# Moving the per-expert output bias from a vector add into the tensor engine's accumulation, with a three-part bf16 bias table and re-timed final-layernorm steps

A Trainium2 kernel in raw Bass, reviewed for correctness before it was run.

## The reference

~~~python
import numpy as np
import jax
import jax.numpy as jnp
def _softmax(x, axis=-1):
    return jax.nn.softmax(x, axis=axis)
def _gelu(x):
    return jax.nn.gelu(x, approximate=True)
def _silu(x):
    return jax.nn.silu(x)
def _sigmoid(x):
    return jax.nn.sigmoid(x)
def _layernorm(x, axis=-1, eps=1e-05):
    m = jnp.mean(x, axis=axis, keepdims=True)
    v = jnp.var(x, axis=axis, keepdims=True)
    return (x - m) / jnp.sqrt(v + eps)
def _scatter_add(tgt, idx, src, axis=0):
    return tgt.at[idx].add(src)
def _segment_sum(src, seg, n):
    return jax.ops.segment_sum(src, seg, n)
kernel_name = 'mk_adj_ffn_d1_adj_r2_a7053f'
def setup_inputs(seed: int=0):
    np.random.seed(seed)
    _w = jnp.asarray
    def _rec_inputs():
        import jax
        import jax.numpy as jnp
        _gk = jax.random.key(seed)
        x = -0.0005207 + 1.001 * jax.random.normal(jax.random.fold_in(_gk, 1), (16, 512, 128), jnp.float32)
        _a = jax.random.bernoulli(jax.random.fold_in(_gk, 2), 0.0078125, (16, 512, 512))
        adj = _a.astype(jnp.int32)
        return (x, adj)
    x, adj = _rec_inputs()
    def _L0_gnn_setup():
        import jax, jax.numpy as jnp
        import numpy as np
        B, N, F_IN, F_OUT = (1, 4096, 128, 128)
        ALPHA = 0.2
        NEG_INF = -9000000000000000.0
        key = jax.random.key(seed)
        ks = jax.random.split(key, 8)
        feat = jax.random.normal(ks[0], (B, N, F_IN), dtype=jnp.float32)
        adj = jax.random.randint(ks[1], (B, N, N), 0, 2, dtype=jnp.int32)
        s = 1.414 * (6.0 / (F_IN + F_OUT)) ** 0.5
        W = jax.random.uniform(ks[2], (F_IN, F_OUT), minval=-s, maxval=s, dtype=jnp.float32)
        a_1 = jax.random.normal(ks[3], (F_OUT, 1), dtype=jnp.float32) * 0.1
        a_2 = jax.random.normal(ks[4], (F_OUT, 1), dtype=jnp.float32) * 0.1
        a_12 = jax.random.normal(ks[5], (F_OUT, F_OUT), dtype=jnp.float32) * (1.0 / F_OUT ** 0.5)
        W_1 = jax.random.uniform(ks[6], (F_IN, F_OUT), minval=-s, maxval=s, dtype=jnp.float32)
        W_2 = jax.random.uniform(ks[7], (F_IN, F_OUT), minval=-s, maxval=s, dtype=jnp.float32)
        return {'feat': feat, 'adj': adj, 'W': W, 'a_1': a_1, 'a_2': a_2, 'a_12': a_12, 'W_1': W_1, 'W_2': W_2}
    _L0_gnn_all = _L0_gnn_setup()
    _L0_gnn_in = {k: v for k, v in _L0_gnn_all.items() if k in ('W', 'a_1', 'a_2', 'a_12', 'W_1', 'W_2')}
    del _L0_gnn_all
    def _L0_ffn_setup():
        import jax, jax.numpy as jnp
        import numpy as np
        B, S, H, F, E, K = (8, 2048, 128, 256, 16, 2)
        EPS = 1e-05
        key = jax.random.key(seed)
        ks = jax.random.split(key, 9)
        sc = 0.02
        return {'x': jax.random.normal(ks[0], (B, S, H), dtype=jnp.float32), 'gate_w': jax.random.normal(ks[1], (H, E), dtype=jnp.float32) * sc, 'gate_b': jnp.zeros((E,), dtype=jnp.float32), 'w1': jax.random.normal(ks[2], (E, H, F), dtype=jnp.float32) * sc, 'b1': jnp.zeros((E, F), dtype=jnp.float32), 'w2': jax.random.normal(ks[3], (E, F, H), dtype=jnp.float32) * sc, 'b2': jnp.zeros((E, H), dtype=jnp.float32), 'gamma': jnp.ones((H,), dtype=jnp.float32), 'beta': jnp.zeros((H,), dtype=jnp.float32)}
    _L0_ffn_all = _L0_ffn_setup()
    _L0_ffn_in = {k: v for k, v in _L0_ffn_all.items() if k in ('gate_w', 'gate_b', 'w1', 'b1', 'w2', 'b2', 'gamma', 'beta')}
    del _L0_ffn_all
    return {'x': x, 'adj': adj, 'L0_gnn_W': _L0_gnn_in['W'], 'L0_gnn_a_1': _L0_gnn_in['a_1'], 'L0_gnn_a_2': _L0_gnn_in['a_2'], 'L0_gnn_a_12': _L0_gnn_in['a_12'], 'L0_gnn_W_1': _L0_gnn_in['W_1'], 'L0_gnn_W_2': _L0_gnn_in['W_2'], 'L0_ffn_gate_w': _L0_ffn_in['gate_w'], 'L0_ffn_gate_b': _L0_ffn_in['gate_b'], 'L0_ffn_w1': _L0_ffn_in['w1'], 'L0_ffn_b1': _L0_ffn_in['b1'], 'L0_ffn_w2': _L0_ffn_in['w2'], 'L0_ffn_b2': _L0_ffn_in['b2'], 'L0_ffn_gamma': _L0_ffn_in['gamma'], 'L0_ffn_beta': _L0_ffn_in['beta']}
def reference(x, adj, L0_gnn_W, L0_gnn_a_1, L0_gnn_a_2, L0_gnn_a_12, L0_gnn_W_1, L0_gnn_W_2, L0_ffn_gate_w, L0_ffn_gate_b, L0_ffn_w1, L0_ffn_b1, L0_ffn_w2, L0_ffn_b2, L0_ffn_gamma, L0_ffn_beta):
    import jax
    import jax.numpy as jnp
    def _L0_gnn_ref(feat, adj, W, a_1, a_2, a_12, W_1, W_2):
        import jax, jax.numpy as jnp
        import numpy as np
        B, N, F_IN, F_OUT = (1, 4096, 128, 128)
        ALPHA = 0.2
        NEG_INF = -9000000000000000.0
        h = jnp.matmul(feat, W)
        Ax = jnp.matmul(h, a_1)
        Ay = jnp.matmul(h, a_2)
        A_xy = jnp.matmul(jnp.matmul(h, a_12), jnp.swapaxes(h, 1, 2))
        logits = jnp.swapaxes(Ax, 1, 2) + Ay + A_xy
        e = jax.nn.leaky_relu(logits, negative_slope=ALPHA)
        e = jnp.where(adj > 0, e, NEG_INF)
        attention = jax.nn.softmax(e, axis=-1)
        h_prime = jnp.matmul(attention, feat)
        h_out = jnp.matmul(feat, W_1) + jnp.matmul(h_prime, W_2)
        return jax.nn.elu(h_out)
    def _L0_ffn_ref(x, gate_w, gate_b, w1, b1, w2, b2, gamma, beta):
        import jax, jax.numpy as jnp
        import numpy as np
        B, S, H, F, E, K = (8, 2048, 128, 256, 16, 2)
        EPS = 1e-05
        gate_logits = x @ gate_w + gate_b
        topk_vals, topk_idx = jax.lax.top_k(gate_logits, K)
        topk_w = jax.nn.softmax(topk_vals, axis=-1)
        h = jax.nn.relu(jnp.einsum('bsh,ehf->bsef', x, w1) + b1)
        expert_out = jnp.einsum('bsef,efh->bseh', h, w2) + b2
        sel = jnp.take_along_axis(expert_out, topk_idx[:, :, :, None], axis=2)
        moe = jnp.sum(topk_w[..., None] * sel, axis=2)
        y = x + moe
        mu = jnp.mean(y, axis=-1, keepdims=True)
        var = jnp.var(y, axis=-1, keepdims=True)
        return (y - mu) / jnp.sqrt(var + EPS) * gamma + beta
    x = x + _L0_gnn_ref(_layernorm(x, axis=-1), adj, L0_gnn_W, L0_gnn_a_1, L0_gnn_a_2, L0_gnn_a_12, L0_gnn_W_1, L0_gnn_W_2)
    x = x + _L0_ffn_ref(_layernorm(x, axis=-1), L0_ffn_gate_w, L0_ffn_gate_b, L0_ffn_w1, L0_ffn_b1, L0_ffn_w2, L0_ffn_b2, L0_ffn_gamma, L0_ffn_beta)
    return x
_drawn_inputs = setup_inputs
def setup_inputs(seed=0):
    import zlib
    import numpy as np
    out = dict(_drawn_inputs(seed))
    spreads = {'L0_ffn_gate_b': (0.0, 0.334),
     'L0_ffn_b1': (0.0, 0.8),
     'L0_ffn_b2': (0.0, 0.308),
     'L0_ffn_gamma': (1.0, 0.2),
     'L0_ffn_beta': (0.0, 0.1)}
    factors = {'L0_gnn_a_2': 5.115, 'L0_ffn_w1': 4.955, 'L0_ffn_w2': 3.901}
    for name, (base, spread) in spreads.items():
        noise = np.random.default_rng([zlib.crc32(name.encode()), seed]).standard_normal(out[name].shape)
        drawn = base * np.exp(spread * noise) if base else spread * noise
        out[name] = jnp.asarray(drawn.astype(out[name].dtype))
    for name, factor in factors.items():
        out[name] = (out[name] * factor).astype(out[name].dtype)
    return out
~~~

## The kernel before

This version passed the check below.

Parts that the change does not touch are left out, as marked.

~~~python
from contextlib import ExitStack
import concourse.bass as bass
from concourse import mybir
F32 = mybir.dt.float32
BF16 = mybir.dt.bfloat16
I32 = mybir.dt.int32
U32 = mybir.dt.uint32
ALU = mybir.AluOpType
ACT = mybir.ActivationFunctionType
AX_X = mybir.AxisListType.X
P = 128
ALPHA = 0.2
NEG_INF = -9e15
EPS = 1e-5
FAR = 1 << 20
def graph_attention_and_routed_experts(nc, x, adj, W, a_1, a_2, a_12, W_1, W_2, gate_w, gate_b, w1, b1, w2, b2,
                                       gamma, beta, out):
    G, N, D = x.shape
    TPG = N // P
    TILES = G * TPG
    TOK = G * N
    E, _, F = w1.shape
    FC = F // P
    K = 2
    assert D == P and N == 512 and FC == 2 and E == 16
    META = 2
    ROW = D + META
    BIN = TOK + P
    PAD_ROW = E * BIN
    TU = 16
    XS = 16
    WS = 12
    NB = 8
    WF = 8
    XT = TOK * K // P + E
    NT = XT - 1
    XC = 2
    SEG = G * E
    XP = XT // XC
    assert XT % TU == 0
    TURNS = XT // TU
    YB = 6
    AB = 2
    VB = 4
    RB = 4
    bins = nc.dram_tensor("expert_bins", (PAD_ROW + P, ROW), F32, kind="Internal").ap()
    results = nc.dram_tensor("expert_results", (TOK * K, D), F32, kind="Internal").ap()
    with ExitStack() as ctx:
        def sb(name, shape, dt=F32):
            return ctx.enter_context(nc.sbuf_tensor(name, shape, dt))
        def sem(name):
            return ctx.enter_context(nc.semaphore(name))
        bank = [ctx.enter_context(nc.psum_tensor(f"bank{i}", [P, 512], F32)) for i in range(8)]
        ident = sb("ident", [P, P])
        ident_bf = sb("ident_bf", [P, P], BF16)
        ones_bf = sb("ones_bf", [P, P], BF16)
        before_bf = sb("before_bf", [P, P], BF16)
        expert_no = sb("expert_no", [P, E])
        bin_start = sb("bin_start", [P, E])
        tile_no = sb("tile_no", [P, XC])
# ... lines 61 to 67 left out
        WT = sb("WT", [P, D])
        a12T = sb("a12T", [P, D])
        C_sb = sb("C_sb", [P, D])
        M_sb = sb("M_sb", [P, D])
        u1 = sb("u1", [P, 1])
        u2 = sb("u2", [P, 1])
        M_rows = sb("M_rows", [P, 2])
        W21 = sb("W21", [P, 2 * D])
        gate_sb = sb("gate_sb", [P, E])
        gate_bias = sb("gate_bias", [P, E])
        w2_sb = sb("w2_sb", [P, E * FC * D])
        b1_rows = sb("b1_rows", [E * FC, P])
        b1_cols = sb("b1_cols", [P, E * FC])
        b2_all = sb("b2_all", [P, E * D])
        gamma_all = sb("gamma_all", [P, D])
        beta_all = sb("beta_all", [P, D])
        x_sb = sb("x_sb", [P, TILES, D])
        token2 = sb("token2", [P, K, TILES], U32)
        row_min = sb("row_min", [P, TPG])
        row_sum = sb("row_sum", [P, TILES])
        gap = sb("gap", [P, TPG])
        gate_tanh = sb("gate_tanh", [P, TPG])
        with ExitStack() as graph_only:
            adj_sb = graph_only.enter_context(nc.sbuf_tensor("adj_sb", [P, TPG, N], I32))
            no_edge = graph_only.enter_context(nc.sbuf_tensor("no_edge", [P, TPG, N], BF16))
            relu4 = graph_only.enter_context(nc.sbuf_tensor("relu4", [P, 2, N], F32))
            prob = graph_only.enter_context(nc.sbuf_tensor("prob", [P, TPG, N], F32))
# ... lines 95 to 124 left out
        PADC = 8
# ... lines 126 to 172 left out
        s_bin = [sem(f"rows_in_bins_{r}") for r in range(RB)]
        s_tab, s_tab_done, s_pad = sem("table_steps"), sem("table_made"), sem("padding_written")
        s_diag, s_spread = sem("table_diagonals_made"), sem("table_spread")
        s_padrow = sem("pad_tile_written")
        s_xg = [sem(f"tokens_loaded_{u}") for u in range(XS)]
        s_tx, s_xgt = sem("xgT_done"), sem("xgT_copied")
        s_mm1, s_hr = sem("hidden_done"), sem("hidden_relu_made")
        s_w1 = [sem(f"expert_w1_loaded_{u}") for u in range(WS)]
        s_mm2, s_y = sem("expert_out_done"), sem("expert_out_made")
        s_sc = [sem(f"results_scattered_{u}") for u in range(XS)]
        s_gap, s_gtanh, s_biased = sem("gap_made"), sem("gate_tanh_made"), sem("bias_added")
        s_yy = [sem(f"results_loaded_{u}") for u in range(YB)]
        s_fvar = sem("final_var_made")
        s_sum, s_fs, s_beta = sem("tokens_summed"), sem("final_stats"), sem("beta_added")
        s_centred, s_fmv, s_frs, s_fo = sem("final_centred"), sem("final_mean_var"), sem("final_rstd"), sem("final_made")
        s_root, s_newton = sem("final_root_made"), sem("final_rstd_steps")
        s_out = sem("out_stored")
        s_landed, s_yy_end = sem("graph_results_landed"), [sem(f"end_results_loaded_{u}") for u in range(2)]
        s_yy_late, s_half_out = sem("late_results_loaded"), sem("last_half_made")
        s_settled = {name: sem(f"waited_{name}") for name in ("Pool", "DVE")}
        def wait_for(eng, s, value):
            if not isinstance(value, int) or value > 0:
                eng.wait_ge(s, value)
        def settle(eng):
            eng.sem_inc(s_settled[eng.engine.name], 1)
        def tiles_of(array, k):
            return array[:, k * TPG:(k + 1) * TPG] if isinstance(k, int) else array[:, bass.ds(k * TPG, TPG)]
        def xg_of(k):
            return x_sb[:, k * TPG:(k + 1) * TPG, :] if isinstance(k, int) else x_sb[:, bass.ds(k * TPG, TPG), :]
        res_v = results.rearrange("(g i p k) d -> g p i (k d)", g=G, p=P, k=K)
        out_v = out.rearrange("g (i p) d -> g p i d", p=P)
# ... lines 204 to 206 left out
        def tile_at(array, k, i):
            t = k * TPG + i
            return array[:, bass.ds(t, 1)] if not isinstance(t, int) else array[:, t:t + 1]
        class Steps:
            def __init__(self, eng, s, turn, each, done=0):
                self.eng, self.s, self.turn, self.each, self.n = eng, s, turn, each, done
            def did(self, ins):
                ins.then_inc(self.s, 1)
                self.n += 1
            def wait(self):
                self.eng.wait_ge(self.s, self.turn * self.each + self.n)
            def end(self):
                assert self.n == self.each, (self.n, self.each)
        def turns(body, after=3):
# ... lines 221 to 225 left out
        def int_registers(eng, table, at, n, high):
# ... lines 227 to 231 left out
            return out, regs
        class TileNumbers:
            def __init__(self, eng, table, high):
                self.eng, self.table, self.high = eng, table, high
                self.held = {}
            def fetch(self, k):
                if k >= TURNS or k in self.held:
                    return
                old = self.held.pop(k - 2, None)
                if old is not None:
                    for r in old[1]:
                        self.eng.free_register(r)
                self.held[k] = int_registers(self.eng, self.table, k * TU, TU, self.high)
            def of(self, t):
                self.fetch(t // TU)
                return self.held[t // TU][0][t % TU]
            def ahead(self, t):
                if t % TU == TU // 2:
                    self.fetch(t // TU + 1)
        LAG = 3
        LOAD_AT, STATS_AT, CENTRE_AT, ROOT_AT, FINAL_AT = 38, 37, 38, 43, 42
        FETCH_AT, STORE_AT = 33, 50
        LOADED, STORED = (NT - 1 - LOAD_AT) // 8 + 1, (NT + LAG - 1 - STORE_AT) // 8 + 1
        def graph_at(t, first):
            return (t - first) // 8 if t >= first and (t - first) % 8 == 0 and (t - first) // 8 < G else None
        def not_finished(t):
            done = (t - E - 7) // 8 + 1 if t >= E + 7 else 0
            return (G - done) * TPG * P * K
        def xT_of(t):
            return bank[t % NB][:, 0:P]
        def hidden_of(t, c):
            return bank[t % NB][:, (1 + c) * P:(2 + c) * P]
        def out_psum(t):
            return bank[t % NB][:, 3 * P:3 * P + D]
        def sums_of(g):
            return acc[:, g % AB, :]
        def free_registers(eng, regs):
            for r in regs:
                eng.free_register(r)
        LATE = 5
        GATE_STEPS, SLOT_STEPS = 3, 2
        def bin_wait(eng, g):
            if g >= 0:
                eng.wait_ge(s_bin[g % RB], 16 * K * TPG * (g // RB + 1))
        def load_expert(eng, e, t):
            eng.dma_start(w1_cur[:, t % WS, :], w1[bass.ds(e, 1)].rearrange("a p f -> p (a f)")).then_inc(s_w1[t % WS], 16)
        block = ctx.enter_context(nc.Block())
        @block.sync
        def _(sp):
            x_v = x.rearrange("g (i p) d -> g p i d", p=P)
            adj_v = adj.rearrange("g (i p) j -> g p i j", p=P)
            def bcast(v, n):
                return v.rearrange("(a n) -> a n", a=1).to_broadcast((P, n))
            def load_x(g):
# ... lines 286 to 294 left out
            sp.dma_start(gate_sb[:, :], gate_w).then_inc(s_gate_w, 16)
            sp.dma_start(gate_bias[:, :], bcast(gate_b, E)).then_inc(s_gate_w, 16)
            load_x(2)
            for g in range(1, G):
                load_adj(g)
                if g + 2 < G:
                    load_x(g + 2)
                if g == 2:
                    sp.dma_start(b1_rows[:, :], b1.rearrange("e (c p) -> (e c) p", p=P)).then_inc(s_late, 16)
                    sp.dma_start(gamma_all[:, :], bcast(gamma, D)).then_inc(s_late, 16)
                    sp.dma_start(beta_all[:, :], bcast(beta, D)).then_inc(s_late, 16)
                if g == 3:
                    sp.dma_start(w2_sb[:, :].rearrange("p (a d) -> p a d", d=D),
                                 w2.rearrange("e (c p) d -> p (e c) d", p=P)).then_inc(s_late, 16)
                if g == 4:
                    sp.dma_start(b2_all[:, :], bcast(b2.rearrange("e d -> (e d)"), E * D)).then_inc(s_late, 16)
            sp.wait_ge(s_const, 1)
            sp.dma_start(bins[PAD_ROW:PAD_ROW + P, :], pad_rows[:, :]).then_inc(s_padrow, 16)
            sp.wait_ge(s_padrow, 16)
            sp.wait_ge(s_tab, 1)
            at, regs = int_registers(sp, base_i, 0, E // 2, PAD_ROW)
            for e in range(E // 2):
                sp.dma_start(bins[bass.ds(at[e], P), :], pad_rows[:, :]).then_inc(s_pad, 16)
            free_registers(sp, regs)
            sp.wait_ge(s_tab_done, 1)
            starts = TileNumbers(sp, first_row_i, PAD_ROW)
            experts = TileNumbers(sp, expert_i, E - 1)
            def load_w1(t):
                wait_for(sp, s_mm1, t - WS + 1)
                load_expert(sp, experts.of(t), t)
            starts.fetch(0)
            experts.fetch(0)
            def store(g):
                sp.wait_ge(s_fo, g + 1)
# ... lines 329 to 335 left out
            for t in range(NT):
                row = starts.of(t)
                wait_for(sp, s_sc[t % XS], 16 * (t // XS))
                sp.dma_start(xg[:, t % XS, :], bins[bass.ds(row, P), :]).then_inc(s_xg[t % XS], 16)
                if t >= WF:
                    load_w1(t)
# ... lines 342 to 346 left out
            for g in range(LOADED, G):
                for t in range(first, 8 * g + E + 7):
                    sp.wait_ge(s_sc[t % XS], 16 * (t // XS + 1))
                first = 8 * g + E + 7
                if g < G - 1:
# ... lines 352 to 365 left out
        def _(pool):
# ... lines 367 to 370 left out
            nc.gpsimd.memset(half[:, :], -0.5)
            nc.gpsimd.memset(pad_rows[:, :], 0.0).then_inc(s_early, 1)
            pool.wait_ge(s_early, 1)
            nc.gpsimd.memset(pad_rows[:, D:D + 1].bitcast(U32), FAR)
# ... lines 375 to 390 left out
            def rstds(o, n, made, done):
                pool.wait_ge(made, n)
                settle(pool)
                nc.gpsimd.tensor_scalar(var_eps[:, o:o + TPG], mv[:, o:o + TPG, 1:2].rearrange("p a b -> p (a b)"), EPS,
                                        None, ALU.add).then_inc(s_pow[o // TPG], 1)
                pool.wait_ge(s_pow[o // TPG], n)
                if o == 0:
                    wait_for(pool, s_feat, n - 1)
                nc.gpsimd.tensor_tensor(rstd[:, o:o + TPG], var_eps[:, o:o + TPG], half[:, o:o + TPG],
                                        ALU.pow).then_inc(done, 1)
            def scatter_row(g, i, j):
                r = g % RB
                nc.gpsimd.indirect_dma_start(bins, bass.IndirectOffsetOnAxis(ap=slots[:, r, i, j:j + 1], axis=0),
                                             row_out[:, r, j, i, :], None).then_inc(s_bin[r], 16)
            def after_masked(k, i):
                if has(k, 0):
                    pool.wait_ge(s_em, k * TPG + i + 1)
            def after_prob(k, n):
                if has(k, 0):
                    pool.wait_ge(s_exp, k * TPG + n)
            def body(k, b, h):
                if has(k, 4):
                    pool.wait_ge(s_slot, k - 3)
                    pool.wait_ge(s_row_out, k - 3)
                    settle(pool)
                    scatter_row(k - 4, 0, 0)
                    after_masked(k, 0)
                    scatter_row(k - 4, 0, 1)
                    after_prob(k, 1)
                    scatter_row(k - 4, 1, 0)
                    after_masked(k, 1)
                    scatter_row(k - 4, 1, 1)
                if has(k, -2):
                    rstds(0, k + 3, s_mv1, s_rs1)
# ... lines 425 to 436 left out
            def scatter_results(t):
                pool.wait_ge(s_y, t + 1)
                nc.gpsimd.indirect_dma_start(results[0:not_finished(t), :],
                                             bass.IndirectOffsetOnAxis(ap=xg[:, t % XS, D:D + 1].bitcast(U32), axis=0),
                                             y[:, t % XS, :], None, bounds_check=not_finished(t) - 1,
                                             oob_is_err=False).then_inc(s_sc[t % XS], 16)
            for t in range(NT):
                scatter_results(t)
        @block.scalar
        def _(act):
# ... lines 447 to 553 left out
            for e in range(E // 2):
                act.dma_start(bins[bass.ds(at[e], P), :], pad_rows[:, :]).then_inc(s_pad, 16)
            free_registers(act, regs)
            act.wait_ge(s_tab_done, 1)
            act.wait_ge(s_late, 16 * LATE)
            act.wait_ge(s_b1_cols, 1)
            experts = TileNumbers(act, expert_i, E - 1)
# ... lines 561 to 600 left out
        def _(pe):
# ... lines 602 to 608 left out
            mm(bank[1][:, D:D + 1], WT[:, :], a1_sb[:, :], start=True, stop=True)
            mm(bank[1][:, D + 1:D + 2], WT[:, :], a2_sb[:, :], start=True, stop=True).then_inc(s_wt, 1)
            pe.wait_ge(s_wt_sb, 3)
            mm(bank[2][:, 0:D], WT[:, :], C_sb[:, :], start=True, stop=True).then_inc(s_wt, 1)
            pe.wait_ge(s_gnn_w, 16 * 2)
            mm(bank[3][:, 0:2 * D], ones[:, :], W21[:, :], start=True, stop=True)
            pe.wait_ge(s_wt_sb, 5)
            mm(bank[1][:, 2 * D:2 * D + 1], ones[:, :], u1[:, :], start=True, stop=True).then_inc(s_wt, 1)
            pe.wait_ge(s_M, 3)
            mm(bank[0][:, 0:1], M_sb[:, :], ones[:, 0:1], start=True, stop=True).then_inc(s_wt, 1)
            def prob_transposes(g, i):
                pe.wait_ge(s_exp, g * TPG + i + 1)
# ... lines 621 to 625 left out
            def scores(k, b, i):
# ... lines 627 to 630 left out
                mm(bank[i % 2][:, :], ident_bf[:, :], no_edge[:, i, :], start=True, stop=False)
                mm(bank[i % 2][:, :], qT[:, b, i * P:(i + 1) * P], featT[:, b, :], start=False, stop=True).then_inc(s_s, 1)
            def values(g, b, i):
                if i == 0:
# ... lines 635 to 680 left out
            def queries(g, b):
                pe.wait_ge(s_ft_sb, g + 1)
                wait_for(pe, s_hv_sb, 2 * g)
                mm(bank[5][:, :], M_sb[:, :], featT[:, b, :], start=True, stop=True).then_inc(s_qt, 1)
            def body(k, b, h):
                if has(k, 1):
# ... lines 687 to 715 left out
                if has(k, 1):
                    values(k - 1, 1 - b, 2)
                    values(k - 1, 1 - b, 3)
            turns(body)
            pe.wait_ge(s_late, 16 * LATE)
            nc.tensor.transpose(bank[1][:, 0:E * FC], b1_rows[:, :], ident[0:E * FC, 0:E * FC]).then_inc(s_b1, 1)
            pe.wait_ge(s_diag, 1)
            for j in range(2):
                last = mm(bank[0][:, j * XT:(j + 1) * XT], ones[0:XP, :], diag[0:XP, j, :], start=True, stop=True)
            last.then_inc(s_spread, 1)
            pe.wait_ge(s_tab_done, 1)
            pe.wait_ge(s_b1_cols, 1)
            experts = TileNumbers(pe, expert_i, E - 1)
            def x_transpose(t):
                pe.wait_ge(s_xg[t % XS], 16 * (t // XS + 1))
                wait_for(pe, s_y, t - NB + 1)
                nc.tensor.transpose(xT_of(t), xg[:, t % XS, 0:D], ident[:, :]).then_inc(s_tx, 1)
            def first(t):
                pe.wait_ge(s_xgt, t + 1)
                pe.wait_ge(s_w1[t % WS], 16 * (t // WS + 1))
                for c in range(FC):
                    m1 = mm(hidden_of(t, c), w1_cur[:, t % WS, c * P:(c + 1) * P], xgT[:, t % NB, :], start=True, stop=True)
                m1.then_inc(s_mm1, 1)
            def second(t):
                e = experts.of(t)
                pe.wait_ge(s_hr, t + 1)
                for c in range(FC):
                    m2 = mm(out_psum(t), hidT[:, t % NB, c * P:(c + 1) * P],
                            w2_sb[:, bass.ds((e * FC + c) * D, D)], start=(c == 0), stop=(c == FC - 1))
                m2.then_inc(s_mm2, 1)
            for step in range(NT + 2 * LAG):
                if 0 <= step - 2 * LAG:
                    second(step - 2 * LAG)
                    experts.ahead(step - 2 * LAG)
                if 0 <= step - LAG < NT:
                    first(step - LAG)
                if step < NT:
                    x_transpose(step)
        @block.vector
        def _(dve):
            V = nc.vector
            def xt(k, i):
                t = k * TPG + i
                return x_sb[:, t, :] if isinstance(t, int) else x_sb[:, bass.ds(t, 1), :].rearrange("p a d -> p (a d)")
            def mask(k):
                dve.wait_ge(s_adj, 16 * (k + 1))
# ... lines 762 to 775 left out
            def scores(k, i):
# ... lines 777 to 779 left out
                V.tensor_tensor_reduce(prob[:, i, :], bank[i % 2][:, :], relu4[:, i % 2, :], -ALPHA, 3e38,
                                       ALU.add, ALU.min, row_min[:, i:i + 1]).then_inc(s_em, 1)
            def inverse_sums(g):
                dve.wait_ge(s_exp, (g + 1) * TPG)
# ... lines 784 to 792 left out
            def elu_sum(g):
# ... lines 794 to 797 left out
                dve.wait_ge(s_e, g + 1)
                zs.wait()
                zs.did(V.scalar_tensor_tensor(out=xg_of(g), in0=z_exp[:, :, :], scalar=1.0, in1=xg_of(g),
                                              op0=ALU.min, op1=ALU.add))
                zs.wait()
                zs.end()
            def feature_shift(g):
# ... lines 805 to 815 left out
            def query_weights():
                dve.wait_ge(s_wt_sb, 5)
                dve.wait_ge(s_wt, 3)
                V.tensor_reduce(M_rows[:, 0:1], bank[2][:, 0:D], AX_X, ALU.add).then_inc(s_M, 1)
                dve.wait_ge(s_M, 1)
                V.tensor_scalar(M_rows[:, 1:2], M_rows[:, 0:1], u2[:, 0:1], -1.0 / D, ALU.subtract, ALU.mult).then_inc(s_M, 1)
                dve.wait_ge(s_M, 2)
                V.tensor_scalar(M_sb[:, :], bank[2][:, 0:D], M_rows[:, 1:2], None, ALU.add).then_inc(s_M, 1)
            def query_bias():
                dve.wait_ge(s_wt, 4)
                V.scalar_tensor_tensor(out=u1[:, :], in0=bank[1][:, 2 * D:2 * D + 1], scalar=-1.0 / D, in1=u1[:, :],
                                       op0=ALU.mult, op1=ALU.add).then_inc(s_u1, 1)
                V.scalar_tensor_tensor(out=W21[:, :], in0=bank[3][:, 0:2 * D], scalar=-1.0 / D, in1=W21[:, :],
                                       op0=ALU.mult, op1=ALU.add).then_inc(s_W21, 1)
                dve.wait_ge(s_wt, 5)
                dve.wait_ge(s_u1, 1)
                V.tensor_tensor(u1[:, :], u1[:, :], bank[0][:, 0:1], ALU.subtract).then_inc(s_u1, 1)
            def first_stats(g):
                dve.wait_ge(s_x[g % 3], 16 * (g // 3 + 1))
                stats(g, 0, s_bn1, s_mv1)
            def body(k, b, h):
                if k == -2:
                    first_stats(0)
                    query_weights()
                    feature_shift(0)
                    query_bias()
                    return
                if k == -1:
                    mask(0)
                    first_stats(1)
                    return
                if has(k, 0):
                    scores(k, 0)
                if has(k, 2):
                    elu_parts(k - 2, b)
                if has(k, 0):
                    scores(k, 1)
                if k == 0:
                    feature_shift(1)
                if has(k, -2):
                    first_stats(k + 2)
                if has(k, 3):
                    gate(k - 3)
                if has(k, 2):
# ... lines 860 to 874 left out
            def gate(g):
# ... lines 876 to 879 left out
                s.did(V.tensor_tensor(logit[:, :, :], bank[7][:, E:E + TPG * E].rearrange("p (a e) -> p a e", a=TPG),
                                      gate_bias[:, :].rearrange("p (a e) -> p a e", a=1).to_broadcast((P, TPG, E)), ALU.add))
                s.wait()
                settle(dve)
                for i in range(TPG):
                    last = V.max(top[:, i, :], logit[:, i, :])
                s.did(last)
                s.wait()
                settle(dve)
                for i in range(TPG):
                    V.max_index(top_no[:, i, :], top[:, i, :], logit[:, i, :])
                wait_for(dve, s_gtanh, g)
                V.tensor_tensor(gap[:, :], top[:, :, 1:2].rearrange("p a b -> p (a b)"),
                                top[:, :, 0:1].rearrange("p a b -> p (a b)"), ALU.subtract).then_inc(s_gap, 1)
                dve.wait_ge(s_gap, g + 1)
                s.did(V.tensor_tensor(onehot[:, :, :].rearrange("p (a k) e -> p a k e", k=K),
                                      expert_no[:, :].rearrange("p (a k e) -> p a k e", a=1, k=1).to_broadcast((P, TPG, K, E)),
                                      top_no[:, :, 0:K].rearrange("p a (k e) -> p a k e", e=1).to_broadcast((P, TPG, K, E)),
                                      ALU.is_equal))
                s.wait()
                oh = onehot[:, :, :].rearrange("p (a k) e -> p a k e", k=K)
                V.tensor_tensor(member[:, :, :], oh[:, :, 0, :], oh[:, :, 1, :], ALU.add).then_inc(s_member, 1)
                s.end()
            def slot(g):
# ... lines 904 to 907 left out
                V.tensor_copy(row_out[:, r, :, :, D:D + 1].rearrange("p j a b -> p j (a b)").bitcast(U32),
                              token2[:, :, g * TPG:(g + 1) * TPG])
                s.wait()
                V.tensor_tensor(picked[:, :, :].rearrange("p (a k) e -> p a k e", k=K),
                                onehot[:, :, :].rearrange("p (a k) e -> p a k e", k=K),
                                place[:, :, :].rearrange("p a (k e) -> p a k e", k=1).to_broadcast((P, TPG, K, E)), ALU.mult)
                s.did(V.tensor_tensor(base[:, g + 1, :], base[:, g, :], bank[7][:, (TPG + 1) * E:(TPG + 2) * E], ALU.add))
                s.wait()
                with nc.allow_low_precision(reason="summed in float32; row numbers are whole"):
                    V.tensor_reduce(slots[:, r, :, :].rearrange("p a k -> p (a k)"), picked[:, :, :], AX_X,
                                    ALU.add).then_inc(s_slot, 1)
                s.end()
            dve.wait_ge(s_const, 1)
# ... lines 921 to 926 left out
            def add_beta(g):
                V.scalar_tensor_tensor(out=xg_of(g), in0=xg_of(g), scalar=-1.0,
                                       in1=beta_all[:, :].rearrange("p (a d) -> p a d", a=1).to_broadcast((P, TPG, D)),
                                       op0=ALU.add, op1=ALU.add).then_inc(s_beta, 1)
            tb = Steps(dve, s_tab, 0, 999)
            dve.wait_ge(s_b1, 1)
            V.tensor_copy(b1_cols[:, :], bank[1][:, 0:E * FC]).then_inc(s_b1_cols, 1)
            dve.wait_ge(s_slots, G * SLOT_STEPS)
            dve.wait_ge(s_late, 16 * LATE)
            tb.did(V.tensor_copy(base_i[:, :], base[:, G, :]))
            starts_of = bin_start[:, :].rearrange("p (a e) -> p a e", a=1).to_broadcast((P, G, E))
            tb.did(V.scalar_tensor_tensor(out=cnt_i[:, :, :], in0=base[:, 1:, :], scalar=float(P - 1), in1=starts_of,
                                          op0=ALU.add, op1=ALU.subtract))
            tb.wait()
            tb.did(V.tensor_scalar(ntile_i[:, :, :], cnt_i[:, :, :], 7, None, ALU.logical_shift_right))
            tb.wait()
            tb.did(V.tensor_copy(scan[0][:, 1:, PADC:], ntile_i[:, :, :]))
            tb.did(V.tensor_copy(ntile[:, 1:, :], ntile_i[:, :, :]))
            for n, by in enumerate((1, 2, 4, 8)):
                tb.wait()
                a, b = scan[n % 2], scan[1 - n % 2]
                tb.did(V.tensor_tensor(b[:, 1:, PADC:], a[:, 1:, PADC:], a[:, 1:, PADC - by:PADC + E - by], ALU.add))
            tb.wait()
            upto = scan[0][:, :, PADC:]
            tb.did(V.tensor_tensor(grown[:, :, :], upto[:, 1:, :], upto[:, 0:G, :], ALU.subtract))
            tb.wait()
            tb.did(V.tensor_tensor(seg_end[:, 1:].rearrange("p (g e) -> p g e", g=G), grown[:, :, :],
                                   scan[0][:, 0:G, PADC + E - 1:PADC + E].to_broadcast((P, G, E)), ALU.add))
            tb.wait()
            tb.did(V.tensor_tensor(seg_skip[:, :, :], ntile[:, 0:G, :],
                                   seg_end[:, 0:SEG].rearrange("p (g e) -> p g e", g=G), ALU.subtract))
            tb.did(V.tensor_tensor(passed[:, :, :],
                                   seg_end[:, 1:].rearrange("p (a s) -> p a s", a=1).to_broadcast((P, XC, SEG)),
                                   tile_no[:, :].rearrange("p (a s) -> p a s", s=1).to_broadcast((P, XC, SEG)), ALU.is_le))
            tb.wait()
            tb.did(V.scalar_tensor_tensor(out=seg_row[:, 0:SEG].rearrange("p (g e) -> p g e", g=G), in0=seg_skip[:, :, :],
                                          scalar=float(P), in1=starts_of, op0=ALU.mult, op1=ALU.add))
            tb.did(V.tensor_reduce(col[:, 3, :], passed[:, :, :], AX_X, ALU.add))
            tb.wait()
            tb.did(V.tensor_tensor(row_step[:, :], seg_row[:, 1:], seg_row[:, 0:SEG], ALU.subtract))
            tb.wait()
            tb.did(V.tensor_tensor(passed_rows[:, :, :], passed[:, :, :],
                                   row_step[:, :].rearrange("p (a s) -> p a s", a=1).to_broadcast((P, XC, SEG)), ALU.mult))
            tb.wait()
            tb.did(V.tensor_reduce(col[:, 1, :], passed_rows[:, :, :], AX_X, ALU.add))
            tb.wait()
            tb.did(V.scalar_tensor_tensor(out=col[:, 2, :], in0=tile_no[:, :], scalar=float(P), in1=col[:, 1, :],
                                          op0=ALU.mult, op1=ALU.add))
            tb.wait()
            for j in range(2):
                for c in range(XC):
                    last = V.tensor_scalar(diag[0:XP, j, c * XP:(c + 1) * XP], ident[0:XP, 0:XP], col[0:XP, 2 + j, c:c + 1],
                                           None, ALU.mult)
            last.then_inc(s_diag, 1)
            dve.wait_ge(s_spread, 1)
            tb.did(V.tensor_copy(segment_i[:, :], bank[0][:, XT:2 * XT]))
            V.tensor_scalar(first_row_i[:, :], bank[0][:, 0:XT], float(PAD_ROW), None, ALU.min)
            tb.wait()
            V.tensor_scalar(expert_i[:, :], segment_i[:, :], E - 1, None, ALU.bitwise_and).then_inc(s_tab_done, 1)
            for g in range(G):
                add_beta(g)
            dve.wait_ge(s_tab_done, 1)
            experts = TileNumbers(dve, expert_i, E - 1)
            def out_of(t):
                e, v = experts.of(t), t % XS
                dve.wait_ge(s_mm2, t + 1)
                V.tensor_tensor(out_psum(t), out_psum(t), b2_all[:, bass.ds(e * D, D)], ALU.add).then_inc(s_biased, 1)
                wait_for(dve, s_sc[v], 16 * (t // XS))
                dve.wait_ge(s_biased, t + 1)
                V.scalar_tensor_tensor(out=y[:, v, :], in0=out_psum(t), scalar=xg[:, v, D + 1:D + 2], in1=xg[:, v, 0:D],
                                       op0=ALU.mult, op1=ALU.add).then_inc(s_y, 1)
            def final_stats(g):
                if g < LOADED:
                    dve.wait_ge(s_yy[g % YB], 16 * (g // YB + 1))
                else:
                    dve.wait_ge(s_yy_end[g - LOADED], 16)
                wait_for(dve, s_fo, g - AB + 1)
                V.tensor_tensor(sums_of(g).rearrange("p (a d) -> p a d", a=TPG), yy[:, g % YB, :, 0:D], yy[:, g % YB, :, D:2 * D],
                                ALU.add).then_inc(s_sum, 1)
                dve.wait_ge(s_sum, g + 1)
                for i in range(TPG):
# ... lines 1008 to 1014 left out
            def variance_eps(g):
                dve.wait_ge(s_fmv, g + 1)
                V.tensor_scalar(final_var[:, g % VB, :], final_mv[:, g % VB, :, 1:2].rearrange("p a b -> p (a b)"), K * K * EPS,
                                None, ALU.add).then_inc(s_fvar, 1)
            def centre(g):
                for i in range(TPG):
# ... lines 1021 to 1024 left out
            def final_sum(g):
                dve.wait_ge(s_frs, g + 1)
                dve.wait_ge(s_centred, g + 1)
                for i in range(TPG):
                    r = V.scalar_tensor_tensor(out=xt(g, i), in0=sums_of(g)[:, i * P:(i + 1) * P],
                                               scalar=final_rstd[:, g % VB, i:i + 1], in1=xt(g, i), op0=ALU.mult, op1=ALU.add)
                r.then_inc(s_fo, 1)
            def final_newton(g):
                n = Steps(dve, s_newton, g, 3)
                v = g % VB
                dve.wait_ge(s_root, g + 1)
                n.did(V.reciprocal(final_rstd[:, v, :], final_root[:, v, :]))
                n.wait()
                n.did(V.scalar_tensor_tensor(out=final_half[:, v, :], in0=final_rstd[:, v, :], scalar=-0.5,
                                             in1=final_rstd[:, v, :], op0=ALU.mult, op1=ALU.mult))
                n.wait()
                n.did(V.tensor_tensor(final_half[:, v, :], final_half[:, v, :], final_var[:, v, :], ALU.mult))
                n.wait()
                V.scalar_tensor_tensor(out=final_rstd[:, v, :], in0=final_half[:, v, :], scalar=1.5,
                                       in1=final_rstd[:, v, :], op0=ALU.add, op1=ALU.mult).then_inc(s_frs, 1)
                n.end()
            dve.wait_ge(s_beta, G)
            for t in range(NT):
                out_of(t)
                experts.ahead(t)
                if graph_at(t, STATS_AT) is not None:
                    final_stats(graph_at(t, STATS_AT))
                    final_variance(graph_at(t, STATS_AT))
                    variance_eps(graph_at(t, STATS_AT))
                if graph_at(t, CENTRE_AT) is not None:
                    centre(graph_at(t, CENTRE_AT))
                if graph_at(t, FINAL_AT) is not None:
                    final_newton(graph_at(t, FINAL_AT))
                    final_sum(graph_at(t, FINAL_AT))
            def last_stats():
                g = G - 1
                b = g % YB
                dve.wait_ge(s_fo, g)
                for h in range(2):
# ... lines 1064 to 1067 left out
                    V.tensor_tensor(sums_of(g)[:, 2 * h * P:(2 * h + 2) * P].rearrange("p (a d) -> p a d", a=2),
                                    yy[:, b, 2 * h:2 * h + 2, 0:D], yy[:, b, 2 * h:2 * h + 2, D:2 * D],
                                    ALU.add).then_inc(s_sum, 1)
                    dve.wait_ge(s_sum, g + 1 + h)
                    for i in range(2 * h, 2 * h + 2):
# ... lines 1073 to 1101 left out
_INS = ["x", "adj", "L0_gnn_W", "L0_gnn_a_1", "L0_gnn_a_2", "L0_gnn_a_12", "L0_gnn_W_1", "L0_gnn_W_2", "L0_ffn_gate_w",
        "L0_ffn_gate_b", "L0_ffn_w1", "L0_ffn_b1", "L0_ffn_w2", "L0_ffn_b2", "L0_ffn_gamma", "L0_ffn_beta"]
def kernel(**inputs):
# ... lines 1105 to 1110 left out
    for name in _INS:
        a = _np.ascontiguousarray(inputs[name])
        arrays[f"in_{name}_dram"] = a
        args.append(nc.dram_tensor(f"in_{name}_dram", a.shape, _mybir.dt.from_np(a.dtype), kind="ExternalInput").ap())
    out = nc.dram_tensor("out_0_dram", arrays["in_x_dram"].shape, _mybir.dt.float32, kind="ExternalOutput").ap()
# ... lines 1116 to 1119 left out
~~~

## The change

The change takes the b2 add off the vector engine, which ran two PSUM passes per expert tile. b2 is cut into three bf16 parts whose sum restores the fp32 value. They go through DRAM to partitions 0, 32 and 64 of a zeroed `b2_sum`, and one bf16 matmul against ones opens each output accumulation group with the bias. That matmul is issued ahead of the wait for the hidden activations so that it fills idle tensor time, and the stats, root, final and store steps move later to match the new pace.

~~~diff
--- before.py
+++ after.py
@@ -42,10 +42,12 @@
     YB = 6
     AB = 2
     VB = 4
     RB = 4
+    PARTS = 3
     bins = nc.dram_tensor("expert_bins", (PAD_ROW + P, ROW), F32, kind="Internal").ap()
     results = nc.dram_tensor("expert_results", (TOK * K, D), F32, kind="Internal").ap()
+    bias_parts = nc.dram_tensor("bias_parts", (PARTS, E, D), BF16, kind="Internal").ap()
     with ExitStack() as ctx:
         def sb(name, shape, dt=F32):
             return ctx.enter_context(nc.sbuf_tensor(name, shape, dt))
         def sem(name):
@@ -77,9 +79,12 @@
         gate_bias = sb("gate_bias", [P, E])
         w2_sb = sb("w2_sb", [P, E * FC * D])
         b1_rows = sb("b1_rows", [E * FC, P])
         b1_cols = sb("b1_cols", [P, E * FC])
-        b2_all = sb("b2_all", [P, E * D])
+        b2_rows = sb("b2_rows", [E, D])
+        b2_rest = sb("b2_rest", [E, 2, D])
+        b2_part = sb("b2_part", [E, PARTS, D], BF16)
+        b2_sum = sb("b2_sum", [PARTS * 32, E * D], BF16)
         gamma_all = sb("gamma_all", [P, D])
         beta_all = sb("beta_all", [P, D])
         x_sb = sb("x_sb", [P, TILES, D])
         token2 = sb("token2", [P, K, TILES], U32)
@@ -186,8 +191,10 @@
         s_sum, s_fs, s_beta = sem("tokens_summed"), sem("final_stats"), sem("beta_added")
         s_centred, s_fmv, s_frs, s_fo = sem("final_centred"), sem("final_mean_var"), sem("final_rstd"), sem("final_made")
         s_root, s_newton = sem("final_root_made"), sem("final_rstd_steps")
         s_out = sem("out_stored")
+        s_b2, s_cut, s_parts = sem("b2_loaded"), sem("b2_cut_steps"), sem("b2_parts_stored")
+        s_cleared, s_b2_sum = sem("b2_sum_cleared"), sem("b2_parts_loaded")
         s_landed, s_yy_end = sem("graph_results_landed"), [sem(f"end_results_loaded_{u}") for u in range(2)]
         s_yy_late, s_half_out = sem("late_results_loaded"), sem("last_half_made")
         s_settled = {name: sem(f"waited_{name}") for name in ("Pool", "DVE")}
         def wait_for(eng, s, value):
@@ -248,10 +255,10 @@
             def ahead(self, t):
                 if t % TU == TU // 2:
                     self.fetch(t // TU + 1)
         LAG = 3
-        LOAD_AT, STATS_AT, CENTRE_AT, ROOT_AT, FINAL_AT = 38, 37, 38, 43, 42
-        FETCH_AT, STORE_AT = 33, 50
+        LOAD_AT, STATS_AT, CENTRE_AT, ROOT_AT, FINAL_AT = 38, 41, 42, 47, 46
+        FETCH_AT, STORE_AT = 37, 55
         LOADED, STORED = (NT - 1 - LOAD_AT) // 8 + 1, (NT + LAG - 1 - STORE_AT) // 8 + 1
         def graph_at(t, first):
             return (t - first) // 8 if t >= first and (t - first) % 8 == 0 and (t - first) // 8 < G else None
         def not_finished(t):
@@ -267,9 +274,11 @@
             return acc[:, g % AB, :]
         def free_registers(eng, regs):
             for r in regs:
                 eng.free_register(r)
-        LATE = 5
+        LATE = 4
+        SPLIT_AT = 9
+        CUTS = 5
         GATE_STEPS, SLOT_STEPS = 3, 2
         def bin_wait(eng, g):
             if g >= 0:
                 eng.wait_ge(s_bin[g % RB], 16 * K * TPG * (g // RB + 1))
@@ -306,9 +315,18 @@
                 if g == 3:
                     sp.dma_start(w2_sb[:, :].rearrange("p (a d) -> p a d", d=D),
                                  w2.rearrange("e (c p) d -> p (e c) d", p=P)).then_inc(s_late, 16)
                 if g == 4:
-                    sp.dma_start(b2_all[:, :], bcast(b2.rearrange("e d -> (e d)"), E * D)).then_inc(s_late, 16)
+                    sp.dma_start(b2_rows[:, :], b2).then_inc(s_b2, 16)
+                if g == SPLIT_AT + 2:
+                    sp.wait_ge(s_cut, CUTS)
+                    sp.dma_start(bias_parts.rearrange("j e d -> e j d"), b2_part[:, :, :]).then_inc(s_parts, 16)
+                if g == SPLIT_AT + 3:
+                    sp.wait_ge(s_parts, 16)
+                    sp.wait_ge(s_cleared, 1)
+                    for j in range(PARTS):
+                        sp.dma_start(b2_sum[32 * j:32 * j + 1, :],
+                                     bias_parts[j:j + 1].rearrange("j e d -> j (e d)")).then_inc(s_b2_sum, 16)
             sp.wait_ge(s_const, 1)
             sp.dma_start(bins[PAD_ROW:PAD_ROW + P, :], pad_rows[:, :]).then_inc(s_padrow, 16)
             sp.wait_ge(s_padrow, 16)
             sp.wait_ge(s_tab, 1)
@@ -408,8 +426,10 @@
             def after_prob(k, n):
                 if has(k, 0):
                     pool.wait_ge(s_exp, k * TPG + n)
             def body(k, b, h):
+                if k == 1:
+                    nc.gpsimd.memset(b2_sum[:, :], 0.0).then_inc(s_cleared, 1)
                 if has(k, 4):
                     pool.wait_ge(s_slot, k - 3)
                     pool.wait_ge(s_row_out, k - 3)
                     settle(pool)
@@ -724,8 +744,9 @@
                 last = mm(bank[0][:, j * XT:(j + 1) * XT], ones[0:XP, :], diag[0:XP, j, :], start=True, stop=True)
             last.then_inc(s_spread, 1)
             pe.wait_ge(s_tab_done, 1)
             pe.wait_ge(s_b1_cols, 1)
+            pe.wait_ge(s_b2_sum, 16 * PARTS)
             experts = TileNumbers(pe, expert_i, E - 1)
             def x_transpose(t):
                 pe.wait_ge(s_xg[t % XS], 16 * (t // XS + 1))
                 wait_for(pe, s_y, t - NB + 1)
@@ -737,12 +758,13 @@
                     m1 = mm(hidden_of(t, c), w1_cur[:, t % WS, c * P:(c + 1) * P], xgT[:, t % NB, :], start=True, stop=True)
                 m1.then_inc(s_mm1, 1)
             def second(t):
                 e = experts.of(t)
+                mm(out_psum(t), ones_bf[0:PARTS * 32, :], b2_sum[:, bass.ds(e * D, D)], start=True, stop=False)
                 pe.wait_ge(s_hr, t + 1)
                 for c in range(FC):
                     m2 = mm(out_psum(t), hidT[:, t % NB, c * P:(c + 1) * P],
-                            w2_sb[:, bass.ds((e * FC + c) * D, D)], start=(c == 0), stop=(c == FC - 1))
+                            w2_sb[:, bass.ds((e * FC + c) * D, D)], start=False, stop=(c == FC - 1))
                 m2.then_inc(s_mm2, 1)
             for step in range(NT + 2 * LAG):
                 if 0 <= step - 2 * LAG:
                     second(step - 2 * LAG)
@@ -832,8 +854,21 @@
                 V.tensor_tensor(u1[:, :], u1[:, :], bank[0][:, 0:1], ALU.subtract).then_inc(s_u1, 1)
             def first_stats(g):
                 dve.wait_ge(s_x[g % 3], 16 * (g // 3 + 1))
                 stats(g, 0, s_bn1, s_mv1)
+            def bias_cut():
+                c = Steps(dve, s_cut, 0, CUTS)
+                dve.wait_ge(s_b2, 16)
+                c.did(V.tensor_copy(b2_part[:, 0, :], b2_rows[:, :]))
+                c.wait()
+                c.did(V.tensor_tensor(b2_rest[:, 0, :], b2_rows[:, :], b2_part[:, 0, :], ALU.subtract))
+                c.wait()
+                c.did(V.tensor_copy(b2_part[:, 1, :], b2_rest[:, 0, :]))
+                c.wait()
+                c.did(V.tensor_tensor(b2_rest[:, 1, :], b2_rest[:, 0, :], b2_part[:, 1, :], ALU.subtract))
+                c.wait()
+                c.did(V.tensor_copy(b2_part[:, 2, :], b2_rest[:, 1, :]))
+                c.end()
             def body(k, b, h):
                 if k == -2:
                     first_stats(0)
                     query_weights()
@@ -843,8 +878,10 @@
                 if k == -1:
                     mask(0)
                     first_stats(1)
                     return
+                if k == SPLIT_AT:
+                    bias_cut()
                 if has(k, 0):
                     scores(k, 0)
                 if has(k, 2):
                     elu_parts(k - 2, b)
@@ -984,16 +1021,12 @@
             tb.wait()
             V.tensor_scalar(expert_i[:, :], segment_i[:, :], E - 1, None, ALU.bitwise_and).then_inc(s_tab_done, 1)
             for g in range(G):
                 add_beta(g)
-            dve.wait_ge(s_tab_done, 1)
-            experts = TileNumbers(dve, expert_i, E - 1)
             def out_of(t):
-                e, v = experts.of(t), t % XS
+                v = t % XS
                 dve.wait_ge(s_mm2, t + 1)
-                V.tensor_tensor(out_psum(t), out_psum(t), b2_all[:, bass.ds(e * D, D)], ALU.add).then_inc(s_biased, 1)
                 wait_for(dve, s_sc[v], 16 * (t // XS))
-                dve.wait_ge(s_biased, t + 1)
                 V.scalar_tensor_tensor(out=y[:, v, :], in0=out_psum(t), scalar=xg[:, v, D + 1:D + 2], in1=xg[:, v, 0:D],
                                        op0=ALU.mult, op1=ALU.add).then_inc(s_y, 1)
             def final_stats(g):
                 if g < LOADED:
@@ -1045,9 +1078,8 @@
                 n.end()
             dve.wait_ge(s_beta, G)
             for t in range(NT):
                 out_of(t)
-                experts.ahead(t)
                 if graph_at(t, STATS_AT) is not None:
                     final_stats(graph_at(t, STATS_AT))
                     final_variance(graph_at(t, STATS_AT))
                     variance_eps(graph_at(t, STATS_AT))
~~~

## The check

The check is the build for the chip, then a run in the instruction-level simulator with its race detector on. The run must end, and the outputs must be finite and agree with the reference within bounds. The ways it can end:

A. it passes
B. a data race: two accesses to the same memory (SBUF, PSUM or DRAM) that nothing orders, a PSUM bank conflict among them
C. a semaphore race: a wait that different increments can meet, or an increment or clear that is not ordered with a wait and can change what the wait sees
D. deadlock or hang: instructions wait on each other for ever, whether the build finds the cycle, the simulator stops, or the run times out
E. NaN or inf turns up in an output or on the way
F. wrong values: finite, but they differ from the reference by more than the check allows
G. a read of memory that was never written or still holds another tile's data, or an access out of bounds
H. the build refuses the kernel: no space, an operand or instruction that the hardware rules do not allow, or a check of the builder such as low-precision accumulation
I. the chip stops the program with an error

## The review, before the run

**Least trusted: the bias matmul ahead of `pe.wait_ge(s_hr, t + 1)`.** Tile t keeps everything in `bank[t % NB]`: `xT_of` in columns 0–127, `hidden_of` in 128–383, `out_psum` in 384–511. Before the change, each PE write to that bank followed the last read of it. `x_transpose` waits for `s_y`, `first` for `s_xgt` and `second` for `s_hr`.

Now `mm(out_psum(t), ones_bf[0:PARTS * 32, :], ...)` is issued before the `s_hr` wait. The relu of `hidden_of(t, c)` may still be reading the same bank over the same partitions. The columns are disjoint, but the Trainium skill's PSUM page says that two engines on one bank and quadrant collide even at different addresses.

Does another wait order them? Before `second(t)`, at PE step t+6, PE has met these:
- `s_hr >= t`, from `second(t-1)`, which covers relu(t-1) only.
- `s_xgt >= t+3`, from `first(t+2)`.
- `s_y >= t-2`, from `x_transpose(t+5)`.
- `s_xg` and `s_w1`, whose loads hang on scatter t-11 and hidden t-10.

The relu loop is left out. DVE's loop does neither xT copies nor relus and Pool cannot read PSUM, so both belong to ScalarE. `NT + LAG - 1` in `STORED` suggests copy(s) and relu(s-3) in ScalarE step s. Then copy(t+2) precedes relu(t), and none of these waits implies that relu(t) is done. The three-step lag makes overlap rarer but is not an order. The old `s_y` wait in `x_transpose` comes ahead of a write to columns that DVE never reads, which fits a design that kept engines apart by whole bank.

**Accumulation.** The bias matmul has `start=True`, and both w2 matmuls have `start=False`. No other PE instruction lies between them, so no other group clears the bits. Hidden results lose only bits, not data. Safe.

**`b2_sum`.** Pool clears it at k=1 (`s_cleared`). SP waits for that and for `s_parts >= 16`, then issues three loads. PE waits for 48 = 16·3, the full total. All 96 rows are written. Safe.

**Cut steps.** There are five `did` calls and `CUTS = 5`. Each dependent step waits. SP waits for 5 before it stores `b2_part`. Safe.

**SP stall.** `bias_cut` opens DVE turn 9 and needs only `s_b2`, loaded at g=4. SP waits at g=11, after inputs that earlier turns need have been issued. `k` must be a Python int, since `s_x[g % 3]` indexes a list, so `k == SPLIT_AT` is met. No cycle.

**`LATE`.** b1, gamma, beta and w2 make four increments of 16. Matches.

**Space and shapes.** `b2_all` took 8 KiB per partition. The new tiles take 0.5 + 1 + 0.75 + 4 = 6.25 KiB. K=96 contraction rows are legal in kind, as K=72 is already used. The slice `e * D` stays within 2048 columns.

**Numerics.** Three bf16 parts carry about 24 bits, and the products with one are exact. Safe.

**DVE.** `out_of` still waits for `s_mm2`. Dropping `s_biased` and the expert registers removes no order that others rely on.

**Re-timing.** NT=143. LOADED stays 14 and STORED stays 12. Root and final counts inside the loops stay 13. Stats and centre drop from 14 graphs in the loop to 13 (41+8·12=137, next 145), so the hidden tail must pick up graph 13. If it is fixed to LOADED, the run hangs. The stats, centre, root and final steps shift by equal amounts: ROOT−STATS is still 6, and the store at 55 against final at 46 leaves PE needing only rows up to about 51. No new cycle is visible.

Moving the bias matmul below the `s_hr` wait would close the main doubt.

A 26%, B 55%, C 2%, D 7%, E 1%, F 3%, G 2%, H 3%, I 1%
Forecast: B

## The result

The version failed with a data race.

~~~text
PsumBankConflict: PSUM bank conflict (core 0): Activation READ(bank0) and the earlier PE WRITE(bank0) both use PSUM bank 0, partitions 0-31, and nothing orders them: the earlier instruction is PE instruction #1161 and engine Activation is only synchronized with PE instructions through #1153. Two engines may not access one 2048-byte PSUM bank within the same 32-partition quadrant at the same time, reads included and whether or not their bytes overlap (here partitions 0-127 on PE and 0-127 on Activation): the bank is one single-ported RAM per partition and the hardware does not arbitrate. On trn2 the NEFF runs to completion and NRT reports TRAINIUM_NC_ERROR_TYPE_PSUM_COLLISION (NRT_EXEC_COMPLETED_WITH_ERR, code 1004), a colliding read can return corrupted data and a colliding Activation or DVE write is mostly dropped; measured for every pairing of a PE write, an Activation read or write and a DVE read or write in one block, clean across quadrants and across banks. Order the two with a semaphore wait, or put them on different banks. (neuron-cc's scheduler fences such pairs, in a pass concourse does not run; Tile serializes the accesses to each PSUM bank.)
Prior Instruction I-9508 :  PE Matmult out=[dt.float32@bank0_set+384:[[512, 128], [1, 128]]] in=[dt.bfloat16@b2_sum_set:R[PE_tmp_9506][[2048, 96], [1, 128]], dt.bfloat16@ones_bf_set:[[128, 96], [1, 128]]] start_tensor_calc=True stop_tensor_calc=False tile_size=(128, 128) tile_position=(0, 0) 
Current Instruction I-4765 : ACT Activation out=[dt.float32@hidT_set:[[2048, 128], [1, 128]]] in=[dt.float32@bank0_set+128:[[512, 128], [1, 128]], dt.float32@b1_cols_set:R[Activation_tmp_4763][[32, 128], [1, 1]], 1, 0] func=ActivationFunctionType.Relu 
~~~

## The repair

A later version passed the same check. Against the failing version:

~~~diff
--- before.py
+++ after.py
@@ -179,19 +179,19 @@
         s_tab, s_tab_done, s_pad = sem("table_steps"), sem("table_made"), sem("padding_written")
         s_diag, s_spread = sem("table_diagonals_made"), sem("table_spread")
         s_padrow = sem("pad_tile_written")
         s_xg = [sem(f"tokens_loaded_{u}") for u in range(XS)]
         s_tx, s_xgt = sem("xgT_done"), sem("xgT_copied")
         s_mm1, s_hr = sem("hidden_done"), sem("hidden_relu_made")
         s_w1 = [sem(f"expert_w1_loaded_{u}") for u in range(WS)]
         s_mm2, s_y = sem("expert_out_done"), sem("expert_out_made")
         s_sc = [sem(f"results_scattered_{u}") for u in range(XS)]
-        s_gap, s_gtanh, s_biased = sem("gap_made"), sem("gate_tanh_made"), sem("bias_added")
+        s_gap, s_gtanh = sem("gap_made"), sem("gate_tanh_made")
         s_yy = [sem(f"results_loaded_{u}") for u in range(YB)]
         s_fvar = sem("final_var_made")
         s_sum, s_fs, s_beta = sem("tokens_summed"), sem("final_stats"), sem("beta_added")
         s_centred, s_fmv, s_frs, s_fo = sem("final_centred"), sem("final_mean_var"), sem("final_rstd"), sem("final_made")
         s_root, s_newton = sem("final_root_made"), sem("final_rstd_steps")
         s_out = sem("out_stored")
         s_b2, s_cut, s_parts = sem("b2_loaded"), sem("b2_cut_steps"), sem("b2_parts_stored")
         s_cleared, s_b2_sum = sem("b2_sum_cleared"), sem("b2_parts_loaded")
         s_landed, s_yy_end = sem("graph_results_landed"), [sem(f"end_results_loaded_{u}") for u in range(2)]
@@ -753,20 +753,20 @@
                 nc.tensor.transpose(xT_of(t), xg[:, t % XS, 0:D], ident[:, :]).then_inc(s_tx, 1)
             def first(t):
                 pe.wait_ge(s_xgt, t + 1)
                 pe.wait_ge(s_w1[t % WS], 16 * (t // WS + 1))
                 for c in range(FC):
                     m1 = mm(hidden_of(t, c), w1_cur[:, t % WS, c * P:(c + 1) * P], xgT[:, t % NB, :], start=True, stop=True)
                 m1.then_inc(s_mm1, 1)
             def second(t):
                 e = experts.of(t)
+                pe.wait_ge(s_hr, t + 1)
                 mm(out_psum(t), ones_bf[0:PARTS * 32, :], b2_sum[:, bass.ds(e * D, D)], start=True, stop=False)
-                pe.wait_ge(s_hr, t + 1)
                 for c in range(FC):
                     m2 = mm(out_psum(t), hidT[:, t % NB, c * P:(c + 1) * P],
                             w2_sb[:, bass.ds((e * FC + c) * D, D)], start=False, stop=(c == FC - 1))
                 m2.then_inc(s_mm2, 1)
             for step in range(NT + 2 * LAG):
                 if 0 <= step - 2 * LAG:
                     second(step - 2 * LAG)
                     experts.ahead(step - 2 * LAG)
                 if 0 <= step - LAG < NT:
~~~

## Which parts matter

Each of these was run through the same check:

- only the part of the repair at lines 188 to 188 (from `s_gap, s_gtanh, s_biased = sem("gap_made"), sem("gate_tanh_made"), sem`) of the failing version: failed with a data race, as before
- only the part of the repair at lines 762 to 763 (from `mm(out_psum(t), ones_bf[0:PARTS * 32, :], b2_sum[:, bass.ds(e * D, D)]`) of the failing version: passed the check

## Why

**The fault.** In `second(t)` the change issues a new matmul ahead of a wait that used to guard the whole group:

`mm(out_psum(t), ones_bf[0:PARTS * 32, :], b2_sum[:, bass.ds(e * D, D)], start=True, stop=False)`
`pe.wait_ge(s_hr, t + 1)`

`hidden_of(t, c)` and `out_psum(t)` are both slices of `bank[t % NB]`: columns 128–383 and 384–511. ScalarE's relu reads the first and the bias matmul writes the second. The bytes are disjoint, but bank and partitions are the same. Before the change, the first write to `out_psum(t)` came after the `s_hr` wait and so after the relu.

**How the message fits.** The earlier instruction is a PE matmul with 96 contraction rows from `b2_sum`, writing `bank0_set+384`; 96 is `PARTS * 32`, so it is the bias matmul. The current one is a Relu reading `bank0_set+128`, which is `hidden_of(t, 0)` for some t with `t % NB` equal to 0.

Both belong to one tile. The relu of tile t-8 is ordered earlier, since `second(t-8)` waited for it. The hidden matmul that feeds the relu of tile t+8 comes after this bias matmul on PE.

The numbers fit tile 0, if the count covers only matmuls and transposes. After the last matmul of `first(0)` PE issues `x_transpose(3)`, two matmuls of `first(1)`, `x_transpose(4)`, two of `first(2)`, `x_transpose(5)`, then the bias matmul of `second(0)`. The last is eighth, and 1161 − 1153 = 8. On this count the latest PE instruction that Activation knows of is the one that raises `s_mm1` in `first(0)`. Nothing shown states what the numbering counts.

**Why neither direction is ordered.** ScalarE's knowledge of PE stops before the bias matmul. PE at that point has met no wait on this relu. For tile 0 there is no earlier `second`, the `s_y` waits are skipped, and what remains is `s_xgt >= 3`, which reports the copies of tiles 0 to 2, and the load waits on `s_xg` and `s_w1`. `s_hr >= 1` comes one line too late.

**The repair.** Moving `pe.wait_ge(s_hr, t + 1)` above the bias matmul removes the fault. PE then touches the bank again only after the relu of that tile has signalled. With only this swap (lines 762 to 763) the version passed. It is a cure and not a silencing, because it adds a real cross-engine order and the same conflict is gone for every tile.

Dropping `s_biased` at line 188 has no bearing. The semaphore had no user left after the change, and that part alone failed with a data race as before.

The other parts of the change needed no repair to pass this check, since the swap alone passed: the three-part bias table, its trip through DRAM, `start=False` on both w2 matmuls, `LATE = 4` and the later layernorm steps.

**What is not settled.** The ScalarE relu lines are left out, so where `s_hr` is incremented is inferred from the passing run, and that ScalarE makes the copies behind `s_xgt` is inferred from the DVE and Pool loops. The checker reports a missing order; it does not show that the two accesses would overlap in time. What the swap costs in speed is not shown.

## On a chip

It would do harm whenever the two accesses meet: the Trainium skill's PSUM page says that a TensorE write and a ScalarE read in one bank and quadrant raise `PSUM_COLLISION` even at disjoint columns, that the run ends with status 1004, and that the colliding read mostly gets wrong data. Here that could corrupt the relu's hidden activations. Whether the timing on a chip would make them meet is not shown.

## The review in hindsight

The review was right in both place and letter. The deciding step was to refuse disjoint columns as a defence and then list every wait PE had met before the new matmul: "The relu loop is left out", yet "none of these waits implies that relu(t) is done". It also named the fix that later passed, moving the bias matmul below the `s_hr` wait.

It argued for a general t. Counting out tile 0 would have made the case plainer: there is no `second(t-1)`, the `s_y` waits are skipped, and of the waits the review listed only `s_xgt >= 3` and those on loads are left. The remark that the lag "makes overlap rarer" was not supported by anything shown, but nothing rested on it. No real flaw.

## What to carry to other kernels

When an instruction is hoisted above a wait to fill idle time, ask what that wait protected beyond the hoisted instruction's own operands. In PSUM the unit to check is bank and 32-partition quadrant, not columns: list every other engine's access to that bank and find the wait that orders each one. Count this out for the first trip too, where waits on earlier tiles are skipped or empty.
